# A change to a kernel

A Trainium2 kernel in raw Bass. Each change is traced through the code before it is run; then its result is given, and at the end why.

## The inputs

From the reference program:

~~~python
kernel_name = 'mk_early_fusion_d1_tok_img1024_r4_339a4b'
~~~

The reference program's inputs, by name, type and shape:

~~~text
x: float32 [64, 3, 96, 96]
txt: float32 [64, 32, 256]
L0_tok_ln1_g: float32 [768]
L0_tok_ln1_b: float32 [768]
L0_tok_W_proj: float32 [768, 256]
L0_tok_b_proj: float32 [256]
L0_tok_ln2_g: float32 [256]
L0_tok_ln2_b: float32 [256]
L0_tok_cls_token: float32 [1, 1, 256]
L0_tok_pos_emb: float32 [1, 37, 256]
L0_attn_wq: float32 [256, 256]
L0_attn_wk: float32 [256, 256]
L0_attn_wv: float32 [256, 256]
L0_ffn_moe_router: float32 [256, 8]
L0_ffn_moe_w13: float32 [8, 256, 1024]
L0_ffn_moe_w2: float32 [8, 512, 256]
~~~

## The kernel

This version passes the check below. Parts that the changes do not touch are left out, as marked.

~~~python
from contextlib import ExitStack
import numpy as np
import concourse.bass as bass
from concourse import mybir
BATCH, CHANNELS, IMAGE, PATCH = 64, 3, 96, 16
GRID = IMAGE // PATCH
PATCHES = GRID * GRID
DIM, TEXT = 256, 32
SEQ = 1 + PATCHES + TEXT
TOKENS = BATCH * SEQ
PATCH_DIM = CHANNELS * PATCH * PATCH
HEADS, HEAD_DIM = 16, 16
EXPERTS, HIDDEN, TOP_K = 8, 512, 2
EPS = 1e-5
P = 128
NT = BATCH * PATCHES // P
KT = PATCH_DIM // P
KD = DIM // P
KH = HIDDEN // P
PAD = 32
# ... lines 21 to 23 left out
BANK = 512
W_EXPERT = KD * 2 * HIDDEN + KH * DIM
G = -(-TOKENS // P)
RING = 6 * SEQ
O_RING = 3 * P
V_RING, VB_RING = 3, 5
W_CHUNK = 512
CHUNKS = EXPERTS * W_EXPERT // W_CHUNK
PART = 1024
PARTS = EXPERTS * W_EXPERT // PART
PART_BUFS = 3
# ... lines 35 to 41 stand in the diff
    fp32, i32, fp16, bf16 = mybir.dt.float32, mybir.dt.int32, mybir.dt.float16, mybir.dt.bfloat16
    ALU, ACT, AX = mybir.AluOpType, mybir.ActivationFunctionType, mybir.AxisListType
    ctx = ExitStack()
    with ctx:
        def sb(name, shape, dt=fp32):
            return ctx.enter_context(nc.sbuf_tensor(name, shape, dt))
        def sem(name):
            return ctx.enter_context(nc.semaphore(name))
# ... lines 50 to 52 left out
        bank = [ctx.enter_context(nc.psum_tensor(f"bank{i}", [P, BANK], fp32)) for i in range(4, 8)]
        quad = ctx.enter_context(nc.psum_tensor("quad", [P, 4, BANK], fp32))
        b4, b5, b6, b7 = bank
# ... lines 56 to 69 left out
        def front():
            with ExitStack() as st:
                def tb(name, shape, dt=fp32):
                    return st.enter_context(nc.sbuf_tensor(name, shape, dt))
                def ring(name, shape, dt=fp32, n=2):
                    return [tb(f"{name}{i}", shape, dt) for i in range(n)]
# ... lines 76 to 85 left out
                g1, b1 = tb("g1", [P, KT]), tb("b1", [P, KT])
                bp = rest[:, 1408 + DIM + EXPERTS:1408 + 2 * DIM + EXPERTS]
                wc = tb("wc", [P, KT, DIM])
                bias = tb("bias", [P, DIM])
                gain = tb("gain", [P, DIM])
                largest, all_max, peak = tb("largest", [P, PARTS]), tb("all_max", [P, 2]), tb("peak", [P, 2])
                parity = tb("parity", [P, 2])
# ... lines 93 to 101 stand in the diff
                st3, mv3, ve3, rs3 = tb("st3", [P, 6]), ring("mv3", [P, 2]), tb("ve3", [P, 1]), ring("rs3", [P, 1])
                st4, mv4, ve4, rs4 = tb("st4", [P, 6]), ring("mv4", [P, 2]), tb("ve4", [P, 1]), ring("rs4", [P, 1])
                x_hi, x_lo = ring("fx_hi", [P, KD, P], fp16), ring("fx_lo", [P, KD, P], fp16)
                rot, qk = tb("rot", [P, 2, 2 * HEADS, HEAD_DIM]), tb("qk", [P, 2 * HEADS, HEAD_DIM])
                qT, kE, kO = (tb(n, [P, 2, RING]) for n in ("qT", "kE", "kO"))
                v = ring("v", [P, HEADS, PAD], n=V_RING)
                vb = ring("vb", [SEQ, HEADS, PAD], n=VB_RING)
                nm_src, nm = ring("nm_src", [SEQ, P]), ring("nm", [P, SEQ], bf16)
                probs = ring("probs", [SEQ, 4, 4 * SEQ])
# ... lines 111 to 113 left out
                w_raw = ring("w_raw", [P, W_CHUNK], n=3)
                names = """ones_set pow_set consts_in bias_in gain_in qkv_in rope_in router_in pos_in pos_added cls_in cls_added
                    sel_col parity_set sel_set tables_set zeroed pads_set spare_zero wg_ready wide_ready bias_mm col_mm bias_ready wc_ready
                    part_max own_max peak_ready scale_step rope_scaled qkv_hi qkv_lo scales_ready
                    stats1 mv1_ready eps1 rstd1 xT0_turned xT1_turned xT0_ready xT1_ready z_mm z_ready stats2 mv2_ready eps2 rstd2
                    zn_ready zg_ready zout_ready
# ... lines 120 to 124 left out
                x_in, h_in, hb_in, z_stored, shift_in, out_stored, xn_stored = (
                    [sem(f"f_{n}{i}") for i in range(2)] for n in "x_in h_in hb_in z_stored shift_in out_stored xn_stored".split())
# ... lines 127 to 132 left out
                first = [P * g // SEQ for g in range(G)]
# ... lines 134 to 137 left out
                HL, ST3, XN, XT, PJ, QT = ({first[g] + k: g for g in range(G)} for k in range(-6, 0))
                BT, ST4, XN2, LG = ({back[g] + k: g for g in range(G)} for k in range(4))
                def patches_before(token):
                    return PATCHES * (token // SEQ) + min(max(token % SEQ - 1, 0), PATCHES)
# ... lines 142 to 160 stand in the diff
                def upto(table, t):
                    return sum(k <= t for k in table)
                def batches(t):
# ... lines 164 to 181 left out
                z_count = {}
                for n in range(NT):
                    z_count[n] = z_count.get(n - 2, 0) + len(list(segments(n)))
# ... lines 185 to 190 stand in the diff
                with nc.Block() as block:
                    @block.sync
                    def _(sp):
                        sp.dma_start(xt[0][:, :], patches[0:P, :]).then_inc(x_in[0], 16)
# ... lines 195 to 199 left out
                        sp.dma_start(xt[1][:, :], patches[P:2 * P, :]).then_inc(x_in[1], 16)
                        sp.dma_start(gain[:, :], ln2_g[None, :].broadcast_to([P, DIM])).then_inc(s["gain_in"], 16)
# ... lines 202 to 205 left out
                        def step(t):
# ... lines 207 to 211 left out
                            if t - 3 in ZM:
                                n = ZM[t - 3]
                                sp.wait_ge(s["zout_ready"], n + 1)
                                for at, row, k in segments(n):
                                    sp.dma_start(h_rows[row:row + k, :], zout[n % 2][at:at + k, :]).then_inc(z_stored[n % 2], 16)
                            if t in HL:
                                g = HL[t]
                                n = last_patch_tile[g]
                                for m in range(max(0, n - 1), n + 1):
                                    sp.wait_ge(z_stored[m % 2], 16 * z_count[m])
# ... lines 222 to 227 left out
                            if t - 1 in ZM:
                                n = ZM[t - 1]
# ... lines 230 to 234 left out
                                sp.dma_start(shift[n % 2][:, :], pos_rows[at:at + P, :]).then_inc(shift_in[n % 2], 16)
# ... lines 236 to 248 left out
                                sp.wait_ge(s["h2_ready"], g + 1)
                                sp.dma_start(out[P * g:P * g + rows[g], :], h2[g % 2][0:rows[g], :]).then_inc(out_stored[g % 2], 16)
                            if t in LG:
# ... lines 252 to 259 stand in the diff
                            if t + 2 in part_step:
                                n = part_step[t + 2]
                                if n >= PART_BUFS:
# ... lines 263 to 275 left out
                    def _(pool):
                        nc.gpsimd.memset(ones[:, :], 1.0).then_inc(s["ones_set"], 1)
                        nc.gpsimd.memset(mean_ones[:, :], 1.0 / PATCH_DIM).then_inc(s["ones_set"], 1)
# ... lines 279 to 312 left out
                        def step(t):
# ... lines 314 to 349 left out
                            if t - 1 in ZM:
                                n = ZM[t - 1]
                                pool.wait_ge(s["mv2_ready"], n + 1)
                                if n >= 1:
                                    pool.wait_ge(s["rstd2"], n)
                                    pool.wait_ge(s["zn_ready"], n)
                                rstd(ve2[:, :], mv2[:, 1:2], rs2[:, :], n, s["eps2"], s["rstd2"])
                            if t + 1 in ZM:
                                n = ZM[t + 1]
# ... lines 359 to 361 left out
                                if n >= 2:
                                    pool.wait_ge(s["z_ready"], n - 1)
                                rstd(ve1[:, :], mv1[n % 2][:, 1:2], rs1[n % 2][:, :], n, s["eps1"], s["rstd1"])
                            if t - 2 in ZM:
                                n = ZM[t - 2]
# ... lines 367 to 375 stand in the diff
                            if t == SCALE_STEP:
                                pool.wait_ge(s["own_max"], 2)
                                nc.gpsimd.partition_all_reduce(peak[:, 1:2], all_max[:, 1:2], P, bass.bass_isa.ReduceOp.max).then_inc(s["peak_ready"], 1)
                            if t == START:
# ... lines 380 to 383 left out
                    def _(dve):
# ... lines 385 to 389 left out
                        def scales(col):
# ... lines 391 to 393 left out
                            then(nc.vector.tensor_scalar(scale[:, one], scale[:, one], 2.0 ** 14, None, ALU.mult))
# ... lines 395 to 398 left out
                        for k in range(KT):
                            nc.vector.tensor_scalar(wg[:, k, :], wp[:, k, :], g1[:, k:k + 1], None, ALU.mult).then_inc(s["wg_ready"], 1)
                        for k in range(KT):
                            nc.vector.tensor_scalar(b1_wide[:, k, :], ones[:, :], b1[:, k:k + 1], None, ALU.mult).then_inc(s["wide_ready"], 1)
# ... lines 403 to 408 left out
                        dve.wait_ge(s["wg_ready"], KT)
                        nc.vector.tensor_tensor(wc[:, :, :], wg, b4[:, None, 0:DIM].broadcast_to([P, KT, DIM]), ALU.subtract).then_inc(s["wc_ready"], 1)
                        dve.wait_ge(s["bias_mm"], 1)
                        dve.wait_ge(s["bias_in"], 16)
                        nc.vector.tensor_tensor(bias[:, :], b5[:, 0:DIM], bp[:, :], ALU.add).then_inc(s["bias_ready"], 1)
                        def qkv_scale():
# ... lines 415 to 417 left out
                            nc.vector.tensor_scalar(rope_sb[:, :, :, :], rope_sb[:, :, :, :], unscale[:, 0:1], None, ALU.mult).then_inc(s["rope_scaled"], 1)
                            nc.vector.tensor_scalar(wqkv_hi[:, :, :], wqkv_sb, scale[:, 0:1], None, ALU.mult).then_inc(s["qkv_hi"], 1)
                            dve.wait_ge(s["qkv_hi"], 1)
                            nc.vector.scalar_tensor_tensor(out=wqkv_lo[:, :, :], in0=wqkv_sb, scalar=scale[:, 0:1], in1=wqkv_hi[:, :, :],
                                                           op0=ALU.mult, op1=ALU.subtract).then_inc(s["qkv_lo"], 1)
                            dve.wait_ge(s["rope_scaled"], 1)
                        def weight_scale():
                            dve.wait_ge(s["part_max"], PARTS)
# ... lines 426 to 428 left out
                            then(nc.vector.tensor_scalar(up_scale[:, :], scale[:, 1:2], 2.0 ** -29, None, ALU.mult))
                            then(nc.vector.tensor_scalar(y_scale[:, :], unscale[:, 1:2], unscale[:, 1:2], 2.0 ** 29, ALU.mult, ALU.mult))
                            nc.vector.tensor_scalar(y_scale[:, :], y_scale[:, :], unscale[:, 1:2], None, ALU.mult).then_inc(s["scales_ready"], 1)
                            dve.wait_ge(s["scales_ready"], 1)
                        def step(t):
                            if 0 <= t < BATCH:
# ... lines 435 to 440 left out
                                nc.vector.tensor_reduce(nm_src[b % 2][:, :].rearrange("p (g j) -> p g j", g=4)[:, :, 0:4],
                                                        quad[0:SEQ, :, 0:4 * SEQ].rearrange("p g (j k) -> p g j k", k=SEQ),
                                                        AX.X, ALU.max, negate=True).then_inc(s["max_ready"], 1)
                            if t in BT:
# ... lines 445 to 447 left out
                                o = b7[0:r, :].rearrange("p (n d) -> p n d", d=PAD)
# ... lines 449 to 454 left out
                                nc.vector.tensor_tensor(att[0:r, :].rearrange("p (n d) -> p n d", d=HEAD_DIM), o[:, :, 0:HEAD_DIM],
                                                        denom[0:r, :, None].broadcast_to([r, HEADS, HEAD_DIM]), ALU.mult).then_inc(s["att_ready"], 1)
                            for n in chunk_step.get(t - 1, ()):
# ... lines 458 to 464 left out
                                nc.vector.scalar_tensor_tensor(out=w_lo[:, cols], in0=w_raw[n % 3][:, :], scalar=scale[:, 1:2], in1=w_hi[:, cols],
                                                               op0=ALU.mult, op1=ALU.subtract).then_inc(s["w_lo_ready"], 1)
                            if t in XT:
# ... lines 468 to 474 left out
                                nc.vector.tensor_tensor(x_lo[g % 2][:, :, 0:r], b5[:, 0:KD * P].rearrange("p (c n) -> p c n", c=KD)[:, :, 0:r],
                                                        x_hi[g % 2][:, :, 0:r], ALU.subtract).then_inc(s["x_lo_ready"], 1)
                            if t in XN:
# ... lines 478 to 483 left out
                                nc.vector.tensor_scalar(xn[g % 2][0:r, :], h[g % 2][0:r, :], mv3[g % 2][0:r, 0:1], rs3[g % 2][0:r, :],
                                                        ALU.subtract, ALU.mult).then_inc(s["xn_ready"], 1)
                            if t in PJ:
# ... lines 487 to 492 left out
                                nc.vector.tensor_tensor(rot[0:r, :, :, :], b4[0:r, :].rearrange("p (n d) -> p n d", d=HEAD_DIM)[:, None, :, :].broadcast_to([r, 2, 2 * HEADS, HEAD_DIM]),
                                                        rope_sb[0:r, g, :, None, :].broadcast_to([r, 2, 2 * HEADS, HEAD_DIM]), ALU.mult).then_inc(s["rot_ready"], 1)
# ... lines 495 to 500 left out
                            if t in XN2:
# ... lines 502 to 508 left out
                                nc.vector.tensor_scalar(xn2[g % 2][0:r, :], h2[g % 2][0:r, :], mv4[g % 2][0:r, 0:1], rs4[g % 2][0:r, :],
                                                        ALU.subtract, ALU.mult).then_inc(s["xn2_ready"], 1)
                            if t - 2 in ZM:
# ... lines 512 to 520 stand in the diff
                                dve.wait_ge(h_in[g % 2], 16 * (g // 2 + 1))
                                if g >= 1:
                                    dve.wait_ge(s["mv3_ready"], g)
                                nc.vector.bn_stats(st3[0:r, :], h[g % 2][0:r, :]).then_inc(s["stats3"], 1)
# ... lines 525 to 528 left out
                            if t in ST4:
# ... lines 530 to 534 left out
                                nc.vector.bn_stats(st4[0:r, :], h2[g % 2][0:r, :]).then_inc(s["stats4"], 1)
# ... lines 536 to 538 left out
                                nc.vector.bn_aggr(mv4[g % 2][0:r, :], st4[0:r, :]).then_inc(s["mv4_ready"], 1)
                            if t - 1 in ZM:
                                n = ZM[t - 1]
# ... lines 542 to 548 stand in the diff
                                nc.vector.bn_aggr(mv2[:, :], st2[:, :]).then_inc(s["mv2_ready"], 1)
                            if t + 1 in ZM:
                                n = ZM[t + 1]
                                dve.wait_ge(x_in[n % 2], 16 * (n // 2 + 1))
                                if n >= 2:
                                    dve.wait_ge(s["mv1_ready"], n - 1)
                                for c in range(2):
                                    nc.vector.bn_stats(st1[n % 2][:, c, :], xt[n % 2][:, c * 384:(c + 1) * 384]).then_inc(s["stats1"], 1)
# ... lines 557 to 560 left out
                            if t == START:
                                dve.wait_ge(s["qkv_in"], 16)
                                nc.vector.tensor_reduce(all_max[:, 0:1], wqkv_sb, AX.XY, ALU.max, apply_absolute_value=True).then_inc(s["own_max"], 1)
                            if t == START + 3:
                                qkv_scale()
                            if t in part_step:
                                n = part_step[t]
# ... lines 568 to 570 left out
                            if t == SCALE_STEP:
                                weight_scale()
                            if t in ZM:
# ... lines 574 to 582 stand in the diff
                    def _(act):
                        def evac(dst, src, signal, **kw):
                            nc.scalar.activation(dst, src, ACT.Copy, **kw).then_inc(signal, 1)
                        def chunks(ap, n):
                            return ap.rearrange("p (c n) -> p c n", c=n)
                        def step(t):
                            if t in XT:
# ... lines 590 to 596 left out
                                evac(x_hi[g % 2][:, :, 0:r], chunks(b5[:, 0:KD * P], KD)[:, :, 0:r], s["x_hi_ready"])
                            if t in LG:
# ... lines 599 to 603 left out
                                evac(xn2T[:, :, 0:r], chunks(b5[:, KD * P:2 * KD * P], KD)[:, :, 0:r], s["xn2T_ready"])
                            if t in QT:
# ... lines 606 to 611 left out
                                for off, at, n in pieces(P * g, rows[g], RING):
                                    turned = b6[:, :].rearrange("p (c n) -> p c n", c=4)[:, :, off:off + n]
                                    to = slice(at, at + n)
                                    evac(qT[:, :, to], turned[:, 0:2, :], s["qk_saved"])
                                    evac(kE[:, :, to], turned[:, 2:4, :], s["qk_saved"], scale=parity[:, 0:1])
                                    evac(kO[:, :, to], turned[:, 2:4, :], s["qk_saved"], scale=parity[:, 1:2])
                            b = t - 2
                            if 0 <= b < BATCH:
# ... lines 620 to 622 left out
                                nc.scalar.activation(probs[b % 2][:, :, :], quad[0:SEQ, :, 0:4 * SEQ], ACT.Exp,
                                                     scale=HEAD_DIM ** -0.5).then_inc(s["probs_ready"], 1)
                            b = t - 3
                            if 0 <= b < BATCH:
# ... lines 627 to 629 left out
                                for off, at, n in pieces(SEQ * b, SEQ, O_RING):
                                    evac(oT[:, :, at:at + n], chunks(b7[:, 0:CH * SEQ], CH)[:, :, off:off + n], s["oT_ready"])
                            b = t - 1
                            if 0 <= b < BATCH:
# ... lines 634 to 636 left out
                                evac(nm[b % 2][:, :], b6[:, 0:SEQ], s["nm_saved"])
                            if t in PJ:
# ... lines 639 to 645 left out
                                if g >= V_RING:
                                    for b in range(first[g - V_RING], last[g - V_RING] + 1):
                                        act.wait_ge(vb_in[b % VB_RING], 16 * vb_count[b])
                                evac(v[g % V_RING][0:r, :, 0:HEAD_DIM], b5[0:r, 0:DIM].rearrange("p (n d) -> p n d", d=HEAD_DIM), s["v_ready"],
                                     scale=unscale[0:r, 0:1])
                            if t in LG:
                                g = LG[t]
                                r = rows[g]
                                act.wait_ge(s["logits_mm"], g + 1)
# ... lines 655 to 670 stand in the diff
                                    act.wait_ge(s["scales_ready"], 1)
                                evac(w_hi[:, n * W_CHUNK:(n + 1) * W_CHUNK], w_raw[n % 3][:, :], s["w_hi_ready"], scale=scale[:, 1:2])
                        each(step)
                    @block.tensor
                    def _(pe):
                        def turn(dst, src, r, signal):
                            for c in range(src.shape[1] // P):
                                to = nc.tensor.transpose(dst[:, c * P:c * P + r], src[:, c * P:(c + 1) * P], idt[0:r, 0:r])
                            to.then_inc(signal, 1)
                        def project(dst, g, cols):
                            r = rows[g]
                            for k in range(KD):
                                for m, (x, w) in enumerate(((x_hi, wqkv_hi), (x_hi, wqkv_lo), (x_lo, wqkv_hi))):
                                    to = nc.tensor.matmul(dst, x[g % 2][:, k, 0:r], w[:, k, cols], start=(k == 0 and m == 0), stop=(k == KD - 1 and m == 2))
                            return to
                        pe.wait_ge(s["consts_in"], 64)
                        pe.wait_ge(s["wg_ready"], KT)
                        pe.wait_ge(s["ones_set"], 2)
                        for k in range(KT):
                            to = nc.tensor.matmul(b4[:, 0:DIM], mean_ones[:, :], wg[:, k, :], start=(k == 0), stop=(k == KT - 1))
                        to.then_inc(s["col_mm"], 1)
                        pe.wait_ge(s["wide_ready"], KT)
                        for k in range(KT):
                            to = nc.tensor.matmul(b5[:, 0:DIM], b1_wide[:, k, :], wp[:, k, :], start=(k == 0), stop=(k == KT - 1))
                        to.then_inc(s["bias_mm"], 1)
                        pe.wait_ge(s["wc_ready"], 1)
                        pe.wait_ge(s["bias_ready"], 1)
                        def step(t):
                            if t in QT:
                                g = QT[t]
                                r = rows[g]
                                pe.wait_ge(s["q_added"], g + 1)
                                pe.wait_ge(s["k_added"], g + 1)
# ... lines 704 to 712 stand in the diff
                                    pe.wait_ge(s["probs_ready"], b - 2)
                                pe.wait_ge(s["qk_saved"], saved[tile_of(SEQ * b + SEQ - 1) + 1])
                                at = SEQ * b % RING
                                high = slice(2 * at + 1, 2 * (at + SEQ), 2)
                                for j, (c, odd) in enumerate(ORDER):
                                    for g in range(4):
                                        band = slice(PAD * g, PAD * (g + 1))
                                        to = nc.tensor.matmul(quad[0:SEQ, g, j * SEQ:(j + 1) * SEQ], upper(qT)[band, c, high],
                                                              upper((kE, kO)[odd])[band, c, high], start=True, stop=True)
                                to.then_inc(s["s_mm"], 1)
                            if t in XT or t in LG:
                                if upto(PJ, t - 1):
                                    pe.wait_ge(s["v_ready"], upto(PJ, t - 1))
                                if upto(LG, t - 1):
                                    pe.wait_ge(s["logits_saved"], upto(LG, t - 1))
                            if t in XT:
                                g = XT[t]
                                pe.wait_ge(s["xn_ready"], g + 1)
                                turn(b5, xn[g % 2][0:rows[g], :], rows[g], s["x_turned"])
                            if t in LG:
                                g = LG[t]
                                pe.wait_ge(s["xn2_ready"], g + 1)
                                turn(b5[:, KD * P:2 * KD * P], xn2[g % 2][0:rows[g], :], rows[g], s["xn2_turned"])
                            if t in BT:
# ... lines 737 to 742 left out
                                for cc in range(CH):
                                    to = nc.tensor.transpose(b7[0:r, cc * P:(cc + 1) * P], oT[:, cc, at:at + r], idt[:, :])
                                to.then_inc(s["o_turned"], 1)
                            if t in PJ:
                                g = PJ[t]
                                r = rows[g]
                                if g == 0:
                                    pe.wait_ge(s["qkv_lo"], 1)
                                pe.wait_ge(s["x_hi_ready"], g + 1)
# ... lines 752 to 768 stand in the diff
                                pe.wait_ge(s["nm_saved"], b + 1)
                                if b >= 1:
                                    pe.wait_ge(s["probs_ready"], b)
# ... lines 772 to 774 left out
                                for j, (c, odd) in enumerate(ORDER):
                                    for g in range(4):
                                        band = slice(PAD * g, PAD * (g + 1))
                                        nc.tensor.matmul(quad[0:SEQ, g, j * SEQ:(j + 1) * SEQ], (kE, kO)[odd][band, c, at:at + SEQ],
                                                         qT[band, c, at:at + SEQ], start=True, stop=False)
                                    for g in range(4):
                                        band = slice(PAD * g, PAD * (g + 1))
# ... lines 782 to 791 stand in the diff
                                pe.wait_ge(s["probs_ready"], b + 1)
# ... lines 793 to 798 stand in the diff
                                    for x in range(4):
                                        n = 4 * cc + x
                                        c, g, odd = n // 8, n % 8 // 2, n % 2
                                        j = 2 * c + odd
                                        to = nc.tensor.matmul(b7[PAD * x:PAD * (x + 1), cc * SEQ:(cc + 1) * SEQ], vb[b % VB_RING][:, n, :],
                                                              probs[b % 2][:, g, j * SEQ:(j + 1) * SEQ], start=True, stop=True)
                                to.then_inc(s["o_mm"], 1)
                            b = t - 1
                            if 0 <= b < BATCH:
                                pe.wait_ge(s["max_ready"], b + 1)
                                pe.wait_ge(s["qk_saved"], saved[upto(QT, t)])
                                if b >= 1:
                                    pe.wait_ge(s["nm_saved"], b)
                                nc.tensor.transpose(b6[:, 0:SEQ], nm_src[b % 2][:, :], idt[0:SEQ, 0:SEQ]).then_inc(s["nm_turned"], 1)
                            if t in PJ or t in LG:
                                if upto(XT, t):
                                    pe.wait_ge(s["x_lo_ready"], upto(XT, t))
                                if upto(PJ, t - 1):
                                    pe.wait_ge(s["v_ready"], upto(PJ, t - 1))
                                if upto(LG, t - 1):
                                    pe.wait_ge(s["logits_saved"], upto(LG, t - 1))
                                if upto(LG, t):
                                    pe.wait_ge(s["xn2T_ready"], upto(LG, t))
# ... lines 822 to 824 left out
                            if t in LG:
                                g = LG[t]
                                r = rows[g]
                                if g == 0:
                                    pe.wait_ge(s["router_in"], 32)
# ... lines 830 to 836 stand in the diff
                                    pe.wait_ge(s["rot_ready"], upto(PJ, t))
# ... lines 838 to 844 stand in the diff
                                    pe.wait_ge(s["rot_ready"], upto(PJ, t))
                                turn(b4, xt[n % 2][:, 384:768], P, s["xT1_turned"])
                        each(step)
        def routing():
            with ExitStack() as st:
                def tb(name, shape, dt=fp32):
                    return st.enter_context(nc.sbuf_tensor(name, shape, dt))
# ... lines 852 to 878 left out
                assert RUN * P <= 2 ** 11
# ... lines 880 to 898 left out
                with nc.Block() as block:
                    @block.gpsimd
                    def _(pool):
# ... lines 902 to 911 left out
                        for j, part_of in enumerate((first_part, weights)):
                            nc.gpsimd.tensor_tensor(part_of[:, :, :], pick[j][:, :, :], gate[j][:, :, None].broadcast_to(BE), ALU.mult).then_inc(parts_ready, 1)
                        pool.wait_ge(parts_ready, 2)
                        nc.gpsimd.tensor_tensor(weights[:, :, :], weights[:, :, :], first_part[:, :, :], ALU.add).then_inc(weights_ready, 1)
                        for n, j, b in groups():
# ... lines 917 to 919 left out
                            nc.gpsimd.tensor_tensor(at_tile[n % SLOTS][:, :, :], in_tile[n % SLOTS][:, :, :],
                                                    spread_over(field, b, TILES), ALU.mult).then_inc(tile_spread, 1)
                    @block.vector
                    def _(dve):
# ... lines 924 to 934 left out
                        for j, (src, top) in enumerate(((logits, best), (rest, second))):
                            then(nc.vector.tensor_reduce(top[:, :], src[:, :, :], AX.X, ALU.max))
                            then(nc.vector.tensor_tensor(hit[:, :, :], src[:, :, :], per_token(top), ALU.is_equal))
                            then(nc.vector.tensor_tensor(key[:, :, :], hit[:, :, :], revb, ALU.mult))
# ... lines 939 to 941 left out
                            if j == 0:
                                then(nc.vector.scalar_tensor_tensor(out=rest[:, :, :], in0=pick[0][:, :, :], scalar=-3.0e38,
                                                                    in1=logits[:, :, :], op0=ALU.mult, op1=ALU.add))
                        nc.vector.tensor_tensor(gap[:, :], second[:, :], best[:, :], ALU.subtract).then_inc(exp_in, 1)
# ... lines 946 to 949 left out
                        nc.vector.tensor_tensor(gate[1][:, :], gate[0][:, :], gap[:, :], ALU.mult).then_inc(gates_ready, 1)
                        dve.wait_ge(counted, 2)
                        then(nc.vector.tensor_copy(before[:, :, :], b4[:, 0:G * EXPERTS].rearrange("p (b e) -> p b e", e=EXPERTS)))
                        then(nc.vector.tensor_copy(total[:, :, :], b5[:, 0:G * EXPERTS].rearrange("p (b e) -> p b e", e=EXPERTS)))
                        src, k, turn = total, 1, 0
                        while k < G:
                            dst = scan[turn]
                            then(nc.vector.tensor_copy(dst[:, 0:k, :], src[:, 0:k, :]))
                            then(nc.vector.tensor_tensor(dst[:, k:, :], src[:, k:, :], src[:, 0:G - k, :], ALU.add))
                            src, k, turn = dst, 2 * k, 1 - turn
# ... lines 960 to 966 left out
                        then(nc.vector.tensor_scalar(first_slot[:, :], tile_end[:, 0:EXPERTS], float(P), None, ALU.mult))
# ... lines 968 to 974 left out
                        then(nc.vector.tensor_scalar(is_expert[:, :, :], is_expert[:, :, :], y_scale[:, :], None, ALU.mult))
                        then(nc.vector.tensor_scalar(expert_of[:, :], expert_f[:, :], float(EXPERTS - 1), None, ALU.min))
                        then(nc.vector.tensor_tensor(before[:, :, :], before[:, :, :], running[:, :, :], ALU.add))
                        then(nc.vector.tensor_tensor(before[:, :, :], before[:, :, :], total[:, :, :], ALU.subtract))
                        then(nc.vector.tensor_tensor(before[:, :, :], before[:, :, :], first_slot[:, None, :].broadcast_to(BE), ALU.add))
                        for j in range(2):
                            then(nc.vector.tensor_tensor(key[:, :, :], before[:, :, :], pick[j][:, :, :], ALU.mult))
# ... lines 982 to 997 left out
                        then(nc.vector.tensor_copy(found[:, :, :], b6[:, 0:RUNS * TILES_MOE].rearrange("p (r t) -> p r t", r=RUNS)))
# ... lines 999 to 1020 left out
                    def _(pe):
# ... lines 1022 to 1024 left out
                        nc.tensor.matmul(b4[:, 0:G * EXPERTS], prefix_h[:, :], flat, start=True, stop=True).then_inc(counted, 1)
# ... lines 1026 to 1035 left out
        def experts():
            with ExitStack() as st:
                def tb(name, shape, dt=fp32):
                    return st.enter_context(nc.sbuf_tensor(name, shape, dt))
                def ring(name, shape, dt=fp32):
                    return [tb(f"{name}{i}", shape, dt) for i in range(2)]
# ... lines 1042 to 1057 left out
                with nc.Block() as block:
# ... lines 1059 to 1077 left out
                    def _(act):
                        def step(t):
                            n, q, half, on, has = part(t - 1)
                            if on:
# ... lines 1082 to 1084 left out
                                nc.scalar.activation(hid_hi[q][:, :, :].rearrange("p c n -> p (c n)"), b4[:, :], ACT.Copy).then_inc(s["hid_hi_ready"], 1)
                            n, q, half, on, has = part(t)
                            if on:
# ... lines 1088 to 1090 left out
                                nc.scalar.activation(silu[q][:, :], quad[:, 2 * q, :], ACT.Silu, scale=unscale[:, 1:2]).then_inc(s["silu_ready"], 1)
# ... lines 1092 to 1099 left out
                    def _(dve):
                        def step(t):
                            n, q, half, on, has = part(t - 1)
                            if on:
# ... lines 1104 to 1106 left out
                                nc.vector.tensor_tensor(hid_lo[q][:, :, :].rearrange("p c n -> p (c n)"), b4[:, :],
                                                        hid_hi[q][:, :, :].rearrange("p c n -> p (c n)"), ALU.subtract).then_inc(s["hid_lo_ready"], 1)
                            n, q, half, on, has = part(t)
                            if on:
# ... lines 1111 to 1114 left out
                                nc.vector.scalar_tensor_tensor(out=hid[q][:, :], in0=quad[:, 2 * q + 1, :], scalar=up_scale[:, :], in1=silu[q][:, :],
                                                               op0=ALU.mult, op1=ALU.mult).then_inc(s["hid_ready"], 1)
                            n, q, half, on, has = part(t + 1)
                            if on:
# ... lines 1119 to 1121 left out
                                nc.vector.tensor_tensor(x_lo[q][:, :, :].rearrange("p c n -> p (c n)"), b5[:, 0:DIM],
                                                        x_hi[q][:, :, :].rearrange("p c n -> p (c n)"), ALU.subtract).then_inc(s["x_lo_ready"], 1)
                            n, q, half, on, has = part(t - 1)
                            if on:
# ... lines 1126 to 1129 left out
                                nc.vector.tensor_scalar(y[q][:, :], (b6, b7)[q][:, 0:DIM], weight[q][:, :], None, ALU.mult).then_inc(s["y_ready"], 1)
                            n, q, half, on, has = part(t + 1)
                            if on:
# ... lines 1133 to 1135 left out
                                nc.vector.tensor_tensor(own[:, :], xg[q][:, DIM:], is_expert[:, n, :],
                                                        ALU.mult).then_inc(s["own_ready"], 1)
# ... lines 1138 to 1143 left out
                    def _(pe):
# ... lines 1145 to 1154 left out
                        def step(t):
# ... lines 1156 to 1164 left out
                            if on:
# ... lines 1166 to 1169 left out
                                terms(quad[:, 2 * q, :], x_hi[q], x_lo[q], KD, expert[n] * W_EXPERT, HIDDEN).then_inc(s["gate_mm"], 1)
# ... lines 1171 to 1231 left out
~~~

## The check

Each version is built for the chip and then run in the instruction-level simulator with its race detector on. The run must end, and the outputs must be finite and agree with the reference within bounds. A version can fail by a data race, a semaphore race, a deadlock, NaN or inf, wrong values, a read of memory that it has not written, or a refusal by the build. The simulator fills memory that was never written with NaN and refuses most reads of bytes that still belong to an earlier tile.

## Change 1, to the kernel above

~~~diff
--- before.py
+++ after.py
@@ -35,7 +35,9 @@
 POS = 160
 TXT_FIRST = 8
 LAST_STEP = BATCH + 8
-CHUNK_FROM = 8
+CHUNK_FROM = 14
+EARLY = [-12, -11, -10, -9, -8, -3, -2]
+EARLIEST = len(EARLY)
 def build(nc, patches, txt, ln1_g, ln1_b, w_proj, b_proj, ln2_g, ln2_b, cls_token, pos_emb,
           cls_place,
           wqkv, router, experts_w, ident, rope, prefix, out):
@@ -93,9 +95,9 @@
                 pick_col = tb("pick_col", [P, 4])
                 sel = tb("sel", [P, 4, SEQ], bf16)
                 rope_sb = tb("rope_sb", [P, G, 2, HEAD_DIM])
-                xt, xT = ring("xt", [P, PATCH_DIM]), tb("xT", [P, PATCH_DIM])
+                xt, xT = ring("xt", [P, PATCH_DIM]), ring("xT", [P, PATCH_DIM])
                 st1, mv1, ve1, rs1 = ring("st1", [P, 2, 6]), ring("mv1", [P, 2]), tb("ve1", [P, 1]), ring("rs1", [P, 1])
-                z, zn, zout, shift = tb("z", [P, DIM]), tb("zn", [P, DIM]), ring("zout", [P, DIM]), ring("shift", [P, DIM])
+                z, zout, shift = ring("z", [P, DIM]), ring("zout", [P, DIM]), ring("shift", [P, DIM])
                 st2, mv2, ve2, rs2 = tb("st2", [P, 6]), tb("mv2", [P, 2]), tb("ve2", [P, 1]), tb("rs2", [P, 1])
                 h, xn, hb, h2, xn2 = (ring(n, [P, DIM]) for n in ("h", "xn", "hb", "h2", "xn2"))
                 att = tb("att", [P, DIM])
@@ -142,19 +144,21 @@
                 last_patch_tile = [(patches_before(P * g + rows[g]) - 1) // P for g in range(G)]
                 need = [min(g for g in range(G) if patches_before(P * g + rows[g]) > P * n and patches_before(P * g) < P * (n + 1))
                         for n in range(NT)]
-                mm_step, latest = [0] * NT, LAST_STEP
-                for n in reversed(range(NT)):
+                mm_step, latest = EARLY + [0] * (NT - EARLIEST), LAST_STEP
+                for n in reversed(range(EARLIEST, NT)):
                     k = min(first[need[n]] - 10, latest - 3)
                     while k in PJ:
                         k -= 1
                     mm_step[n] = latest = k
                 ZM = {k: n for n, k in enumerate(mm_step)}
-                START = mm_step[0] - 5
+                START = mm_step[0] - 2
+                assert mm_step[EARLIEST] > 2 and all(mm_step[n] <= first[need[n]] - 10 for n in range(NT))
+                XL = {mm_step[n] - (2 if n < EARLIEST else 5): n for n in range(2, NT)}
                 chunk_step = {}
                 for n in range(CHUNKS):
                     chunk_step.setdefault(CHUNK_FROM + n * (LAST_STEP - 9 - CHUNK_FROM) // CHUNKS, []).append(n)
-                part_step = {START + 5 + n: n for n in range(PARTS)}
-                SCALE_STEP = START + 5 + PARTS
+                part_step = {START + 2 + n: n for n in range(PARTS)}
+                SCALE_STEP = START + 2 + PARTS
                 assert SCALE_STEP < CHUNK_FROM
                 def tile_of(token):
                     return token // P
@@ -185,6 +189,8 @@
                 def upper(ap):
                     return ap[:, :, :].bitcast(bf16)
                 ORDER = [(c, j) for c in range(2) for j in range(2)]
+                def z_bank(n):
+                    return b4 if n >= EARLIEST else (b7, b6)[n % 2]
                 def each(step):
                     for t in range(START, LAST_STEP):
                         step(t)
@@ -252,8 +258,8 @@
                                 g = LG[t]
                                 sp.wait_ge(s["xn2_ready"], g + 1)
                                 sp.dma_start(xn_rows[P * g:P * g + rows[g], 0:DIM], xn2[g % 2][0:rows[g], :]).then_inc(xn_stored[g % 2], 16)
-                            if t + 5 in ZM and ZM[t + 5] >= 2:
-                                n = ZM[t + 5]
+                            if t in XL:
+                                n = XL[t]
                                 sp.wait_ge(s["mv1_ready"], n - 1)
                                 sp.wait_ge(s["xT1_turned"], n - 1)
                                 sp.dma_start(xt[n % 2][:, :], patches[P * n:P * (n + 1), :]).then_inc(x_in[n % 2], 16)
@@ -367,9 +373,7 @@
                                 if n == 0:
                                     pool.wait_ge(s["gain_in"], 16)
                                 pool.wait_ge(s["zn_ready"], n + 1)
-                                if n >= 2:
-                                    pool.wait_ge(z_stored[n % 2], 16 * z_count[n - 2])
-                                nc.gpsimd.tensor_tensor(zout[n % 2][:, :], zn[:, :], gain[:, :], ALU.mult).then_inc(s["zg_ready"], 1)
+                                nc.gpsimd.tensor_tensor(zout[n % 2][:, :], zout[n % 2][:, :], gain[:, :], ALU.mult).then_inc(s["zg_ready"], 1)
                                 pool.wait_ge(s["zg_ready"], n + 1)
                                 pool.wait_ge(shift_in[n % 2], 16 * (n // 2 + 1))
                                 nc.gpsimd.tensor_tensor(zout[n % 2][:, :], zout[n % 2][:, :], shift[n % 2][:, :], ALU.add).then_inc(s["zout_ready"], 1)
@@ -512,9 +516,9 @@
                                 n = ZM[t - 2]
                                 dve.wait_ge(s["rstd2"], n + 1)
                                 dve.wait_ge(s["mv2_ready"], n + 1)
-                                if n >= 1:
-                                    dve.wait_ge(s["zg_ready"], n)
-                                nc.vector.tensor_scalar(zn[:, :], z[:, :], mv2[:, 0:1], rs2[:, :], ALU.subtract, ALU.mult).then_inc(s["zn_ready"], 1)
+                                if n >= 2:
+                                    dve.wait_ge(z_stored[n % 2], 16 * z_count[n - 2])
+                                nc.vector.tensor_scalar(zout[n % 2][:, :], z[n % 2][:, :], mv2[:, 0:1], rs2[:, :], ALU.subtract, ALU.mult).then_inc(s["zn_ready"], 1)
                             if t in ST3:
                                 g = ST3[t]
                                 r = rows[g]
@@ -542,7 +546,7 @@
                                 dve.wait_ge(s["z_ready"], n + 1)
                                 if n >= 1:
                                     dve.wait_ge(s["mv2_ready"], n)
-                                nc.vector.bn_stats(st2[:, :], z[:, :]).then_inc(s["stats2"], 1)
+                                nc.vector.bn_stats(st2[:, :], z[n % 2][:, :]).then_inc(s["stats2"], 1)
                                 dve.wait_ge(s["stats2"], n + 1)
                                 if n >= 1:
                                     dve.wait_ge(s["rstd2"], n)
@@ -574,9 +578,9 @@
                                 n = ZM[t]
                                 dve.wait_ge(s["z_mm"], n + 1)
                                 dve.wait_ge(s["rstd1"], n + 1)
-                                if n >= 1:
-                                    dve.wait_ge(s["zn_ready"], n)
-                                nc.vector.scalar_tensor_tensor(out=z[:, :], in0=b4[:, 0:DIM], scalar=rs1[n % 2][:, :], in1=bias[:, :],
+                                if n >= 2:
+                                    dve.wait_ge(s["zn_ready"], n - 1)
+                                nc.vector.scalar_tensor_tensor(out=z[n % 2][:, :], in0=z_bank(n)[:, 0:DIM], scalar=rs1[n % 2][:, :], in1=bias[:, :],
                                                                op0=ALU.mult, op1=ALU.add).then_inc(s["z_ready"], 1)
                         each(step)
                     @block.scalar
@@ -655,16 +659,23 @@
                                 if g == 0:
                                     act.wait_ge(s["pads_set"], V_RING + 3)
                                 evac(logits[0:r, g, :], b5[0:r, KD * P:KD * P + EXPERTS], s["logits_saved"])
-                            if t + 2 in ZM:
+                            if t + 1 in ZM and ZM[t + 1] < EARLIEST:
+                                n = ZM[t + 1]
+                                act.wait_ge(s["xT0_turned"], n + 1)
+                                if n >= 2:
+                                    act.wait_ge(s["z_mm"], n - 1)
+                                evac(xT[n % 2][:, 0:384], quad[:, 2 * (n % 2), 0:384], s["xT0_ready"])
+                                act.wait_ge(s["xT1_turned"], n + 1)
+                                evac(xT[n % 2][:, 384:768], quad[:, 2 * (n % 2) + 1, 0:384], s["xT1_ready"])
+                            if t + 2 in ZM and ZM[t + 2] >= EARLIEST:
                                 n = ZM[t + 2]
                                 act.wait_ge(s["xT0_turned"], n + 1)
-                                if n >= 1:
-                                    act.wait_ge(s["z_mm"], n)
-                                evac(xT[:, 0:384], b4[:, 0:384], s["xT0_ready"])
-                            if t + 1 in ZM:
+                                act.wait_ge(s["z_mm"], n - 1)
+                                evac(xT[n % 2][:, 0:384], b4[:, 0:384], s["xT0_ready"])
+                            if t + 1 in ZM and ZM[t + 1] >= EARLIEST:
                                 n = ZM[t + 1]
                                 act.wait_ge(s["xT1_turned"], n + 1)
-                                evac(xT[:, 384:768], b4[:, 0:384], s["xT1_ready"])
+                                evac(xT[n % 2][:, 384:768], b4[:, 0:384], s["xT1_ready"])
                             for n in chunk_step.get(t, ()):
                                 act.wait_ge(w_in[n % 3], 16 * (n // 3 + 1))
                                 if n == 0:
@@ -704,9 +715,13 @@
                                 pe.wait_ge(s["qk_saved"], saved[g])
                                 if batches(t - 2):
                                     pe.wait_ge(s["nm_saved"], batches(t - 2))
+                                if g == 0:
+                                    pe.wait_ge(s["z_ready"], upto(ZM, t - 1))
                                 turn(b6, qk[0:r, :, :].rearrange("p n d -> p (n d)"), r, s["qk_turned"])
                             b = t
                             if 0 <= b < BATCH:
+                                if b == 0:
+                                    pe.wait_ge(s["xT1_ready"], EARLIEST)
                                 if b >= 1:
                                     pe.wait_ge(s["max_ready"], b)
                                 if b >= 3:
@@ -752,17 +767,17 @@
                                 pe.wait_ge(s["x_lo_ready"], g + 1)
                                 if g >= 1:
                                     pe.wait_ge(s["rot_ready"], g)
-                                if upto(ZM, t):
+                                if upto(ZM, t) > EARLIEST:
                                     pe.wait_ge(s["z_ready"], upto(ZM, t))
-                                if upto(ZM, t + 1):
+                                if upto(ZM, t + 1) > EARLIEST:
                                     pe.wait_ge(s["xT0_ready"], upto(ZM, t + 1))
                                 project(b4[0:r, :], g, slice(0, 2 * DIM)).then_inc(s["qk_mm"], 1)
-                            if t in ZM:
+                            if t in ZM and ZM[t] >= EARLIEST:
                                 n = ZM[t]
                                 pe.wait_ge(s["xT0_ready"], n + 1)
                                 pe.wait_ge(s["xT1_ready"], n + 1)
                                 for k in range(KT // 2):
-                                    nc.tensor.matmul(b4[:, 0:DIM], xT[:, k * P:(k + 1) * P], wc[:, k, :], start=(k == 0), stop=False)
+                                    nc.tensor.matmul(b4[:, 0:DIM], xT[n % 2][:, k * P:(k + 1) * P], wc[:, k, :], start=(k == 0), stop=False)
                             b = t - 2
                             if 0 <= b < BATCH:
                                 pe.wait_ge(s["max_ready"], batches(t))
@@ -782,10 +797,10 @@
                                         to = nc.tensor.matmul(quad[0:SEQ, g, j * SEQ:(j + 1) * SEQ], sel[band, j, :], nm[b % 2][band, :],
                                                               start=False, stop=True)
                                 to.then_inc(s["st_mm"], 1)
-                            if t in ZM:
+                            if t in ZM and ZM[t] >= EARLIEST:
                                 n = ZM[t]
                                 for k in range(KT // 2, KT):
-                                    to = nc.tensor.matmul(b4[:, 0:DIM], xT[:, k * P:(k + 1) * P], wc[:, k, :], start=False, stop=(k == KT - 1))
+                                    to = nc.tensor.matmul(b4[:, 0:DIM], xT[n % 2][:, k * P:(k + 1) * P], wc[:, k, :], start=False, stop=(k == KT - 1))
                                 to.then_inc(s["z_mm"], 1)
                             b = t - 3
                             if 0 <= b < BATCH:
@@ -793,6 +808,8 @@
                                 pe.wait_ge(vb_in[b % VB_RING], 16 * vb_count[b])
                                 if upto(BT, t):
                                     pe.wait_ge(s["att_ready"], upto(BT, t))
+                                if b == 0:
+                                    pe.wait_ge(s["z_ready"], EARLIEST)
                                 if b >= 1:
                                     pe.wait_ge(s["oT_ready"], oT_saved[b])
                                 for cc in range(CH):
@@ -830,7 +847,23 @@
                                 for k in range(KD):
                                     to = nc.tensor.matmul(b5[0:r, KD * P:KD * P + EXPERTS], xn2T[:, k, 0:r], router_sb[:, k, :], start=(k == 0), stop=(k == KD - 1))
                                 to.then_inc(s["logits_mm"], 1)
-                            if t + 2 in ZM:
+                            if t + 1 in ZM and ZM[t + 1] < EARLIEST:
+                                n = ZM[t + 1]
+                                pe.wait_ge(x_in[n % 2], 16 * (n // 2 + 1))
+                                if n >= 2:
+                                    pe.wait_ge(s["xT1_ready"], n - 1)
+                                turn(quad[:, 2 * (n % 2), :], xt[n % 2][:, 0:384], P, s["xT0_turned"])
+                                turn(quad[:, 2 * (n % 2) + 1, :], xt[n % 2][:, 384:768], P, s["xT1_turned"])
+                            if t in ZM and ZM[t] < EARLIEST:
+                                n = ZM[t]
+                                pe.wait_ge(s["xT0_ready"], n + 1)
+                                pe.wait_ge(s["xT1_ready"], n + 1)
+                                if n >= 2:
+                                    pe.wait_ge(s["z_ready"], n - 1)
+                                for k in range(KT):
+                                    to = nc.tensor.matmul(z_bank(n)[:, 0:DIM], xT[n % 2][:, k * P:(k + 1) * P], wc[:, k, :], start=(k == 0), stop=(k == KT - 1))
+                                to.then_inc(s["z_mm"], 1)
+                            if t + 2 in ZM and ZM[t + 2] >= EARLIEST:
                                 n = ZM[t + 2]
                                 pe.wait_ge(x_in[n % 2], 16 * (n // 2 + 1))
                                 if upto(PJ, t):
@@ -838,7 +871,7 @@
                                 if n >= 1:
                                     pe.wait_ge(s["z_ready"], n)
                                 turn(b4, xt[n % 2][:, 0:384], P, s["xT0_turned"])
-                            if t + 1 in ZM:
+                            if t + 1 in ZM and ZM[t + 1] >= EARLIEST:
                                 n = ZM[t + 1]
                                 pe.wait_ge(s["xT0_ready"], n + 1)
                                 if upto(PJ, t):
~~~

### Trace

**Step 1. Hunks in order.**
- Constants: `CHUNK_FROM` goes from 8 to 14; `EARLY` gives seven fixed steps, and `EARLIEST` is 7.
- Buffers: `xT` and `z` become rings of two; `zn` goes away.
- Schedule: `mm_step`, `START`, `XL`, `part_step` and `SCALE_STEP` change, with a new assert. `z_bank` picks b7/b6 for early tiles.
- SP: patch loads follow `XL`.
- Pool: gain multiplies `zout` in place; the `z_stored` wait is gone there.
- DVE: `zn` is written into `zout[n % 2]` with the `z_stored` wait in place of `zg_ready`; z, stats2 and z_bank reads use the ring, and the z write waits `zn_ready >= n - 1`.
- ACT: early evacuations come from quad, late ones from b4.
- PE: early transposes go into quad, early matmuls into b7/b6, and new waits stand before the first QT, `b == 0` scores and `b == 0` output. Late paths are gated on `EARLIEST`.

**Step 2. Do the asserts hold?** SEQ is 69, G is 35, NT is 18. PJ is `first[g] - 2`: -2, -1, 1, 3, 5, 7, 9, 10, 12, 14, 16, 18, 20, 22, 23, 25 and so on. The downward loop gives tile 17 step 47, then 43, 39, 34, 30, 26, 21, 17, 13 (tile 9), 8 (tile 8), 4 (tile 7). So `mm_step[7] = 4 > 2`. The bounds for tiles 0 to 4 are -10, -9, -5, -1, 2, against -12, -11, -10, -9, -8; tiles 5 and 6 have room too. W_EXPERT is 3072, so PARTS is 24, START is -14 and SCALE_STEP is 12 < 14. The old recipe gives START -23 and SCALE_STEP 6 < 8, which agrees with passing. There are 48 chunks at `14 + n * 49 // 48`, last 61; DVE handles that one at 62, inside the range ending at 71.

**Step 3. Patch loads.** `XL` keys are -12, -11, -10, -5, -4, then -1, 3, 8 and on, all distinct. Tile 2 at SP step -12 waits `mv1_ready >= 1` and `xT1_turned >= 1`. DVE gives the first at step -13, and PE turns tile 0 at -13. Both readers of `xt[0]` are then finished, because xT1 is the last transpose and matmuls complete in program order. Tile 7 at -1 needs tile 5, turned at -4. No later step is waited for.

**Step 4. Can early transposes overwrite quad banks before ACT reads them?** Tile n uses banks `2*(n%2)` and the next one. Tiles 0 and 1 use separate pairs. Tile 2 at PE step -11 waits `xT1_ready >= 1`; ACT issues xT0 before xT1 and its queue is strict FIFO, so both reads of tile 0 are over. Within one tile, ACT reads one bank while PE may write the other, which the Trainium skill's PSUM page permits. The last tile closes with `pe.wait_ge(s["xT1_ready"], EARLIEST)` before the `b == 0` scores at step 0. No printed step uses quad earlier.

**Step 5. xT ring.** ACT tile n waits `z_mm >= n - 1`, the matmul of n-2, reader of the same slot. PE's early matmul waits both ready counts at n+1. ACT tile 7 at step 2 waits `z_mm >= 6`, tile 5's matmul. The ring is safe.

**Step 6. b6 and b7.** Even tiles write b7, odd ones b6. Matmul n waits `z_ready >= n - 1`, DVE's read of n-2. The first QT is at -1; its wait is `upto(ZM, -2)` = 7, so z 6, done at the end of DVE step -2, is included. PE's nm transpose into b6 follows it in program order. b7's first later user is the output matmul at step 3, after `z_ready >= EARLIEST`.

**Step 7. b4 across the change of regime.** The prologue has `pe.wait_ge(s["wc_ready"], 1)`, so DVE's read of b4 is over. Projections at -2, -1 and 1 skip the z waits rightly, as early tiles leave b4 alone. At 2, tile 7's xT0 goes to b4. At 3, PJ sees `upto(ZM, 4)` = 8 > 7 and waits `xT0_ready >= 8`. xT1 then waits `rot_ready`, the matmul at 4 waits xT1, and PJ at 5 waits `z_ready >= 8`. Every handover of the bank has its wait.

**Step 8. Is z overwritten while read?** z(n) waits `zn_ready >= n - 1`, completion of zn(n-2). bn_stats(n-2) fed that through `mv2_ready`. `rs1` is protected by Pool's `z_ready >= n - 1`.

**Step 9. mv2 is still single; did the weakened wait expose it?** Formerly z(n) waited for zn(n-1) ahead of bn_aggr(n). Now at DVE step -10 the queue is zn(0), bn_stats(1), `wait_ge(s["stats2"], 2)`, then bn_aggr(1), which overwrites `mv2`. zn(0) read it as a scalar. `rstd2 >= 1` says nothing about zn(0). However bn_stats(1) stands behind zn(0) on a strict FIFO engine, and its completion is awaited before bn_aggr(1). That makes it a write after a read, separated by a completed instruction. `rs2` is guarded directly by Pool's `zn_ready >= n`.

**Step 10. zout.** zn(n) waits `z_stored[n % 2] >= 16 * z_count[n - 2]`. Can mixed increments meet it? Stores of n are issued only after `zout_ready >= n + 1`, which follows zn(n), which follows completion of the n-2 stores. So increments of different tiles of one parity never overlap. Pool's in-place multiply waits `zn_ready`, and its add waits `zg_ready`. The removed Pool wait is inherited through zn. HL at -6 needs tile 0, stored by SP at -9.

**Step 11. Deadlock in the dense stretch.** At DVE step -10: zn(0) needs `rstd2` from Pool -11; stats2(1) needs z(1) from DVE -11; stats1(3) needs XL at -11; z(2) needs PE step -10, which needs ACT at -11, and `zn_ready` 1, already issued. Pool -10 then needs mv2(1) and zn(0), ahead in DVE's queue. At PE -2 the order is XT 1, PJ 0, matmul 6, while DVE does XT and PJ before z(6). At step 12 Pool waits `own_max` 2 after its tile 9 rstd1, whose `mv1_ready` precedes the scale block on DVE. No cycle shows. Pool lines 314 to 349 and SP lines 230 to 234 are left out.

**Step 12. Part loads.** They begin at SP step -14 and run through DVE step 11, later than before. Their buffers and waits are left out. The last part read still precedes SCALE_STEP and chunk 0's evacuation at 14, which awaits `scales_ready`.

**Step 13. Operands and space.** DVE takes one PSUM input in the z instruction, Pool touches SBUF only, and ACT writes SBUF. Each bank output is at most 512 fp32. Growth is 3072 B for xT plus 1024 for z, minus 1024 for zn; the total cannot be formed.

**Step 14. Weighing.** No printed fault remains. The riskiest new access is bn_aggr overwriting `mv2` one tile behind zn, closed by `dve.wait_ge(s["stats2"], n + 1)`. Remaining doubt lies in the space total and the unseen part buffers. The forecast is a pass.

Verdict before the run: it passes the check (chance of passing: 82 in 100).

### Result

The version passed the check. It also gave the right result on a Trainium2 chip.

## Why change 1 passed

A near version deadlocked:

~~~text
DeadlockException: Deadlock detected!
simulate(): machine quiescent with 30 timeline(s) still parked — deadlock:
  Core 0: DVE waits for an instruction of its own.
  Core 0: DVE is stuck at I-2112 (TensorScalarPtr, kernel.py:585): f_zn_ready (Sem147) is 0 and must be >= 1. DVE I-2115 (TensorScalarPtr, kernel.py:523) would add 1, but comes 2 instructions after this wait, on the same engine; 17 more instructions would add to it.
[cut]
~~~

From that version to this one (the hunks that bear on the fault; 2 others are left out):

~~~diff
--- before.py
+++ after.py
@@ -98,5 +98,5 @@
                 xt, xT = ring("xt", [P, PATCH_DIM]), ring("xT", [P, PATCH_DIM])
                 st1, mv1, ve1, rs1 = ring("st1", [P, 2, 6]), ring("mv1", [P, 2]), tb("ve1", [P, 1]), ring("rs1", [P, 1])
-                z, zn, zout, shift = tb("z", [P, DIM]), tb("zn", [P, DIM]), ring("zout", [P, DIM]), ring("shift", [P, DIM])
+                z, zout, shift = ring("z", [P, DIM]), ring("zout", [P, DIM]), ring("shift", [P, DIM])
                 st2, mv2, ve2, rs2 = tb("st2", [P, 6]), tb("mv2", [P, 2]), tb("ve2", [P, 1]), tb("rs2", [P, 1])
                 h, xn, hb, h2, xn2 = (ring(n, [P, DIM]) for n in ("h", "xn", "hb", "h2", "xn2"))
@@ -519,7 +517,7 @@
                                 dve.wait_ge(s["rstd2"], n + 1)
                                 dve.wait_ge(s["mv2_ready"], n + 1)
-                                if n >= 1:
-                                    dve.wait_ge(s["zg_ready"], n)
-                                nc.vector.tensor_scalar(zn[:, :], z[:, :], mv2[:, 0:1], rs2[:, :], ALU.subtract, ALU.mult).then_inc(s["zn_ready"], 1)
+                                if n >= 2:
+                                    dve.wait_ge(z_stored[n % 2], 16 * z_count[n - 2])
+                                nc.vector.tensor_scalar(zout[n % 2][:, :], z[n % 2][:, :], mv2[:, 0:1], rs2[:, :], ALU.subtract, ALU.mult).then_inc(s["zn_ready"], 1)
                             if t in ST3:
                                 g = ST3[t]
@@ -581,7 +579,7 @@
                                 dve.wait_ge(s["z_mm"], n + 1)
                                 dve.wait_ge(s["rstd1"], n + 1)
-                                if n >= 1:
-                                    dve.wait_ge(s["zn_ready"], n)
-                                nc.vector.scalar_tensor_tensor(out=z[:, :], in0=z_bank(n)[:, 0:DIM], scalar=rs1[n % 2][:, :], in1=bias[:, :],
+                                if n >= 2:
+                                    dve.wait_ge(s["zn_ready"], n - 1)
+                                nc.vector.scalar_tensor_tensor(out=z[n % 2][:, :], in0=z_bank(n)[:, 0:DIM], scalar=rs1[n % 2][:, :], in1=bias[:, :],
                                                                op0=ALU.mult, op1=ALU.add).then_inc(s["z_ready"], 1)
                         each(step)
~~~

The easiest place to break is DVE's own queue in the dense start. Tiles 0, 1 and 2 run at steps -12, -11 and -10, while tile n's zn is issued under `if t - 2 in ZM`, two steps after its z.

In the near version z is one buffer, and z(n) waits `zn_ready` for n. DVE therefore reaches z(1) at step -11 needing 1, but zn(0) is issued only at step -10, behind that wait. The message says exactly this: I-2112 needs `f_zn_ready` >= 1, and I-2115 would add it but comes later on the same engine. The 17 further instructions are the zn of the other tiles, 18 in all.

This version waits `dve.wait_ge(s["zn_ready"], n - 1)` under `if n >= 2`. z(1) has no such wait, and z(2) at step -10 needs 1, which zn(0) supplies earlier in that step. The relaxed wait is safe because z is now a ring, so z(n) overwrites only tile n-2's data.

In the passing kernel tiles stood at least three steps apart: zn(0) at -16 preceded z(1) at -15. The rule, that an in-order engine cannot be released by its own later instruction, comes from the message and the code.

The trace in hindsight. The forecast was right. Step 11 decided it: at DVE step -10 it has "`zn_ready` 1, already issued", which for z(2) is a fact separating this version from the deadlocked one. Step 8 closed the matching overwrite risk. Neither said that z(1) has no such wait, though that is where the near version stuck.

The recount agrees: `mm_step` for tiles 7 to 17, PARTS 24, SCALE_STEP 12 and last chunk step 61.

Step 14 ranked the `mv2` reuse as riskiest, while the run points at the `zn_ready` wait. Steps 11, 12 and 13 leaned on left-out lines; the pass settles the doubts about the space total and the part buffers. The version also ran right on the chip.

To carry over. When pipeline steps are packed closer together, list each engine's instructions in order across neighbouring steps and check that no wait needs an increment issued later on that same engine. If such a wait is relaxed by one tile, check that its buffer became a ring of two.
